# A change to a kernel

A Trainium2 kernel in Tile for eight cores. Each change is traced through the code before it is run; then its result is given, and at the end why.

## The inputs

From the reference program:

~~~python
kernel_name = 'mk_flamingo_gated_d2_seqx_r4_e2530a'
~~~

The reference program's inputs, by name, type and shape, before any split over the cores:

~~~text
x: bfloat16 [8, 112, 256]
ctx_1024: bfloat16 [8, 375, 256]
g_xattn: bfloat16 [2]
g_ffn: bfloat16 [2]
L0_xattn_Wq: bfloat16 [256, 256]
L0_xattn_Wkv: bfloat16 [256, 512]
L0_xattn_Wp: bfloat16 [256, 256]
L0_xattn_bp: bfloat16 [256]
L0_xattn_ln_g: bfloat16 [16]
L0_xattn_ln_b: bfloat16 [16]
L0_ffn_weight: bfloat16 [256, 256]
L0_ffn_aux_weight1: bfloat16 [256, 256]
L0_ffn_aux_weight2: bfloat16 [256, 256]
L0_ffn_bias: bfloat16 [256]
L1_xattn_Wq1: bfloat16 [256, 512]
L1_xattn_Wk1: bfloat16 [256, 512]
L1_xattn_Wv1: bfloat16 [256, 512]
L1_xattn_Wk2: bfloat16 [256, 512]
L1_xattn_Wv2: bfloat16 [256, 512]
L1_xattn_Wo: bfloat16 [512, 256]
L1_xattn_bo: bfloat16 [256]
L1_ffn_gate_w: bfloat16 [8, 256]
L1_ffn_gate_up_proj: bfloat16 [8, 2048, 256]
L1_ffn_down_proj: bfloat16 [8, 256, 1024]
~~~

## The kernel

This version passes the check below.

~~~python
import concourse.bass as bass
from concourse import mybir
BF = mybir.dt.bfloat16
F16 = mybir.dt.float16
F32 = mybir.dt.float32
A = mybir.ActivationFunctionType
OP = mybir.AluOpType
X = mybir.AxisListType.X
GROUP = [list(range(8))]
EPS = 1e-5
ALL = ("core_a", "core_b", "hbm")
T, C = 112, 375
CAP = 384
def input_shard_spec():
    return {
        "x": (ALL, None, None),
        "ctx_1024": (ALL, None, None),
        "L1_ffn_gate_up_proj": (ALL, None, None),
        "L1_ffn_down_proj": (ALL, None, None),
    }
def kernel(tc, ins, outs):
    nc = tc.nc
    out = outs[0]
    with (
        tc.sbuf_pool(name="w", bufs=1) as wp,
        tc.sbuf_pool(name="sb", bufs=1) as sp,
        tc.sbuf_pool(name="rot", bufs=3) as rp,
        tc.psum_pool(name="ps", bufs=1) as pp,
    ):
        n_ps = [0]
        def psum(tag, shape, dt=F32):
            n_ps[0] += 1
            return pp.tile(shape, dt, tag=tag, name=f"{tag}{n_ps[0]}", bufs={"s": 2, "st": 3}.get(tag, 1))
        def sb(name, shape, dt=BF):
            return sp.tile(shape, dt, name=name, tag=name)
        def load(t, src):
            nc.sync.dma_start(out=t, in_=src)
        def rows(key):
            return ins[key].rearrange("(k p) n -> p k n", p=128)
        def wload(key, n):
            t = wp.tile([128, ins[key].shape[0] // 128, n], BF, name=key + "_t", tag=key)
            load(t[:], rows(key))
            return t
        def row(ap):
            return ap.rearrange("(o n) -> o n", o=1)
        ctx_t = sb("ctx_t", [125, 3, 256])
        load(ctx_t[:], ins["ctx_1024"][0].rearrange("(c p) f -> p c f", p=125))
        wk0 = wp.tile([128, 2, 256], BF, name="wk0", tag="wk0")
        load(wk0[:], rows("L0_xattn_Wkv")[:, :, 0:256])
        wq = wload("L0_xattn_Wq", 256)
        x_t = sb("x_t", [T, 256])
        load(x_t[:], ins["x"][0])
        fa1 = wload("L0_ffn_aux_weight1", 256)
        fw = wload("L0_ffn_weight", 256)
        fa2 = wload("L0_ffn_aux_weight2", 256)
        grow = sb("grow", [1, 2, 16])
        load(grow[:, 0, :], row(ins["L0_xattn_ln_g"]))
        load(grow[:, 1, :], row(ins["L0_xattn_ln_b"]))
        wv0 = wp.tile([128, 2, 256], BF, name="wv0", tag="wv0")
        load(wv0[:], rows("L0_xattn_Wkv")[:, :, 256:512])
        gates = sb("gates", [1, 4])
        load(gates[:, 0:2], row(ins["g_xattn"]))
        load(gates[:, 2:4], row(ins["g_ffn"]))
        bias = sb("bias", [1, 3, 256])
        load(bias[:, 0, :], row(ins["L0_xattn_bp"]))
        load(bias[:, 1, :], row(ins["L1_xattn_bo"]))
        load(bias[:, 2, :], row(ins["L0_ffn_bias"]))
        wpj = wload("L0_xattn_Wp", 256)
        wk2 = wload("L1_xattn_Wk2", 512)
        wv2 = wload("L1_xattn_Wv2", 512)
        wq1 = wload("L1_xattn_Wq1", 512)
        wk1 = wload("L1_xattn_Wk1", 512)
        wv1 = wload("L1_xattn_Wv1", 512)
        gun = wp.tile([128, 16, 256], BF, name="gun", tag="gun")
        for z in range(2):
            load(
                gun[:, 8 * z : 8 * z + 8, :],
                ins["L1_ffn_gate_up_proj"][0, 1024 * z : 1024 * (z + 1), :].rearrange("(i p) h -> p i h", p=128),
            )
        wo = wload("L1_xattn_Wo", 256)
        dnn = wp.tile([128, 2, 1024], BF, name="dnn", tag="dnn")
        load(dnn[:], ins["L1_ffn_down_proj"][0].rearrange("(k p) i -> p k i", p=128))
        gw = sb("gw", [8, 256])
        load(gw[:], ins["L1_ffn_gate_w"][:, :])
        order = tc.manual_schedule(
            engines={mybir.EngineType.PE, mybir.EngineType.Activation, mybir.EngineType.DVE}
        )
        order.__enter__()
        pool_order = tc.manual_schedule(engines={mybir.EngineType.Pool})
        pool_order.__enter__()
        ident = sb("ident", [128, 128])
        nc.gpsimd.memset(ident[:], 0.0)
        nc.gpsimd.affine_select(
            out=ident[:], in_=ident[:], compare_op=OP.not_equal, fill=1.0, base=0,
            pattern=[[-1, 128]], channel_multiplier=1,
        )
        nc.scalar.preload_act_table_set("natural_log_exp_and_others")
        epsc = sb("epsc", [128, 1], F32)
        nc.vector.memset(epsc[:], EPS)
        mhalf = sb("mhalf", [128, 1], F32)
        nc.vector.memset(mhalf[:], -0.5)
        ones = sb("ones", [128, 128])
        nc.vector.memset(ones[:], 1.0)
        p_dve = nc.vector.partition_id()
        own = bass.ds(p_dve + 256, 1)
        q_nat = sb("q_nat", [T, 16, 32])
        nc.vector.memset(q_nat[:], 0.0)
        k_nat = sb("k_nat", [125, 3, 16, 32])
        nc.vector.memset(k_nat[:], 0.0)
        nc.vector.memset(k_nat[:, :, :, 16:17], 0.25)
        gro = sb("gro", [1, 2, 4, 32])
        nc.gpsimd.memset(gro[:], 0.0)
        nc.gpsimd.memset(gro[:, 0, :, 16:17], 1.0)
        cen = sb("cen", [128, 2, 256])
        nc.gpsimd.memset(cen[:], -1.0 / 256)
        for k in range(2):
            nc.gpsimd.affine_select(
                out=cen[:, k, :], in_=cen[:, k, :], compare_op=OP.not_equal, fill=1.0 - 1.0 / 256, base=128 * k,
                pattern=[[-1, 256]], channel_multiplier=1,
            )
        def warm_pe(n):
            p = psum("o", [128, 4, 128])
            for _ in range(n):
                nc.tensor.matmul(p[:], ident[:], ident[:].unsqueeze(1).broadcast_to([128, 4, 128]), start=True, stop=True)
        def ln_stats(src, name, on_act=False):
            st = rp.tile([T, 6], F32, tag="ln_st", name=name + "_st")
            nc.vector.bn_stats(st[:], src)
            mv = rp.tile([T, 2], F32, tag="ln_mv", name=name + "_mv")
            nc.vector.bn_aggr(mv[:], st[:])
            rs = rp.tile([T, 1], F32, tag="ln_rs", name=name + "_rs")
            ve = rp.tile([T, 1], F32, tag="ln_ve", name=name + "_ve")
            if on_act:
                nc.scalar.activation(ve[:], mv[:, 1:2], A.Ln, bias=epsc[0:T, :])
                nc.scalar.activation(rs[:], ve[:], A.Exp, scale=-0.5)
            else:
                nc.vector.tensor_scalar_add(ve[:], mv[:, 1:2], EPS)
                nc.gpsimd.tensor_tensor(rs[:], ve[:], mhalf[0:T, :], op=OP.pow)
            return mv, rs
        def transpose2(dst, src, tag="st"):
            p = psum(tag, [128, 2, T], BF)
            for k in range(2):
                nc.tensor.transpose(p[:, k, :], src[:, k * 128 : (k + 1) * 128], ident[0:T, 0:T])
            nc.vector.tensor_copy(dst, p[:])
        def centred_w(key, src, sums, eng0, eng1):
            mu = sb("mu" + key, [128, 2, 16], F32)
            sums.reduce_sum(mu[:], src[:].rearrange("p k (h d) -> p k h d", d=16), axis=X)
            mb = sb("mb" + key, [128, 2, 16])
            eng0.tensor_scalar(mb[:], mu[:], 1.0 / 16, None, op0=OP.mult)
            wc = sb("wc" + key, [128, 2, 16, 16])
            for k, eng in enumerate((eng0, eng1)):
                eng.tensor_tensor(
                    wc[:, k], src[:, k, :].rearrange("p (h d) -> p h d", d=16),
                    mb[:, k, :].unsqueeze(2).broadcast_to([128, 16, 16]), op=OP.subtract,
                )
            return wc
        def sumsq(src_ps, np_, nch, name):
            sq = sb(name + "_sq", [np_, nch, 256], F32)
            nc.scalar.activation(sq[:], src_ps, A.Square)
            ss = sb(name + "_ss", [np_, nch * 16], F32)
            nc.vector.reduce_sum(ss[:], sq[:].rearrange("p c (h d) -> p (c h) d", d=16), axis=X)
            return ss
        def rstd(ss, np_, nch, name):
            ve = sb(name + "_ve", [np_, nch * 16], F32)
            nc.scalar.activation(ve[:], ss[:], A.Ln, bias=epsc[0:np_, :], scale=1.0 / 16)
            rs = sb(name + "_rs", [np_, nch * 16], F32)
            nc.scalar.activation(rs[:], ve[:], A.Exp, scale=-0.5)
            return rs
        def head_scale(dst, src_ps, rs, np_, nch):
            for c in range(nch):
                nc.vector.tensor_tensor(
                    dst[:, c], src_ps[:, c, :].rearrange("p (h d) -> p h d", d=16),
                    rs[:, c * 16 : (c + 1) * 16].unsqueeze(2).broadcast_to([np_, 16, 16]), op=OP.mult,
                )
        ga1T = sb("ga1T", [128, 2, 256])
        fwT = sb("fwT", [128, 2, 256])
        a12 = sb("a12", [128, 2, 256])
        w012 = sb("w012", [128, 2, 256])
        def fold(step, eng, tag="s"):
            p = psum(tag, [128, 2, 256], BF if step == 0 else F32)
            for m in range(2):
                for k in range(2):
                    ms = slice(m * 128, (m + 1) * 128)
                    if step == 0:
                        nc.tensor.transpose(p[:, k, ms], fa1[:, m, k * 128 : (k + 1) * 128], ident[:])
                    elif step == 1:
                        nc.tensor.matmul(p[:, m, :], fw[:, k, ms], cen[:, k, :], start=(k == 0), stop=(k == 1))
                    elif step == 2:
                        nc.tensor.matmul(p[:, m, :], ga1T[:, k, ms], fa2[:, k, :], start=(k == 0), stop=(k == 1))
                    else:
                        nc.tensor.matmul(p[:, m, :], fwT[:, k, ms], a12[:, k, :], start=(k == 0), stop=(k == 1))
            eng((ga1T, fwT, a12, w012)[step][:], p[:])
        warm_pe(2)
        ctxT = sb("ctxT", [128, 2, C])
        for k in range(2):
            pt = psum("st", [128, 3, 128], BF)
            for c in range(3):
                nc.tensor.transpose(pt[:, c, 0:125], ctx_t[:, c, k * 128 : (k + 1) * 128], ident[0:125, 0:125])
            nc.scalar.copy(ctxT[:, k, :].rearrange("p (c f) -> p c f", c=3), pt[:, :, 0:125])
        warm_pe(2)
        fold(0, nc.scalar.copy, "o")
        wkc = centred_w("k", wk0, nc.vector, nc.vector, nc.gpsimd)
        for z in range(2):
            nc.gpsimd.tensor_copy(gro[:, z, :, 0:16], grow[:, z, :].unsqueeze(1).broadcast_to([1, 4, 16]))
        wqc = centred_w("q", wq, nc.vector, nc.gpsimd, nc.gpsimd)
        v0 = sb("v0", [125, 3, 16, 17])
        nc.gpsimd.memset(v0[:, :, :, 16:17], 1.0)
        P0 = [sb(f"P0_{j}", [125, 3, 128]) for j in range(6)]
        P1 = [sb(f"P1_{j}", [125, 4, 128]) for j in range(4)]
        for t in P0 + P1:
            nc.gpsimd.memset(t[:, :, T:128], 0.0)
        identf = sb("identf", [T, T], F32)
        nc.gpsimd.tensor_copy(identf[:], ident[0:T, 0:T])
        ovf = sb("ovf", [T, 8, 256])
        nc.gpsimd.memset(ovf[:], 0.0)
        selTa = sb("selTa", [128, CAP // 128, 8, 128])
        nc.gpsimd.memset(selTa[:, :, :, T:128], 0.0)
        dgw = sb("dgw", [T, 8, 128])
        nc.gpsimd.memset(dgw[:, :, T:128], 0.0)
        slots = sb("slots", [T, 8 * T], F16)
        nc.gpsimd.iota(slots[:], [[1, 8 * T]], base=1, channel_multiplier=0, allow_small_or_imprecise_dtypes=True)
        before = sb("before", [T, T])
        rest = sb("rest", [T, T])
        for t, fill in ((before, 0.0), (rest, 1.0)):
            nc.gpsimd.memset(t[:], 1.0 - fill)
            nc.gpsimd.affine_select(
                out=t[:], in_=t[:], compare_op=OP.is_gt, fill=fill, base=0, pattern=[[1, T]], channel_multiplier=-1,
            )
        mvx, rsx = ln_stats(x_t[:], "lnx", True)
        kpa = psum("s", [125, 2, 256])
        kpb = psum("s", [125, 1, 256])
        for c in range(3):
            for k in range(2):
                nc.tensor.matmul(
                    kpa[:, c, :] if c < 2 else kpb[:, 0, :], ctxT[:, k, c * 125 : (c + 1) * 125],
                    wkc[:, k].rearrange("p h d -> p (h d)"), start=(k == 0), stop=(k == 1),
                )
        xn = sb("xn", [T, 256])
        nc.vector.tensor_scalar(xn[:], x_t[:], mvx[:, 0:1], rsx[:], op0=OP.subtract, op1=OP.mult)
        xnT = sb("xnT", [128, 2, T])
        p = psum("st", [128, 2, T], BF)
        for k in range(2):
            nc.tensor.transpose(p[:, k, :], xn[:, k * 128 : (k + 1) * 128], ident[0:T, 0:T])
        gp = psum("st", [128, 2])
        for z in range(2):
            nc.tensor.matmul(
                gp[:, z : z + 1], gro[:, z].rearrange("p a b -> p (a b)"), ones[0:1, 0:1], start=True, stop=True
            )
        gbk = sb("gbk", [128, 2], F32)
        nc.vector.tensor_copy(gbk[:], gp[:])
        gbq = sb("gbq", [128, 2], F32)
        nc.vector.tensor_scalar_mul(gbq[:], gbk[:], 4.0)
        vpa = psum("o", [125, 2, 256])
        vpb = psum("st", [125, 256])
        for c in range(3):
            for k in range(2):
                nc.tensor.matmul(
                    vpa[:, c, :] if c < 2 else vpb[:], ctxT[:, k, c * 125 : (c + 1) * 125],
                    wv0[:, k, :], start=(k == 0), stop=(k == 1),
                )
        ssa = sumsq(kpa[:], 125, 2, "ka")
        nc.scalar.copy(xnT[:], p[:])
        ssb = sumsq(kpb[:], 125, 1, "kb")
        fold(1, nc.scalar.copy, "st")
        qp = psum("st", [T, 1, 256])
        for k in range(2):
            nc.tensor.matmul(
                qp[:, 0, :], xnT[:, k, :], wqc[:, k].rearrange("p h d -> p (h d)"), start=(k == 0), stop=(k == 1)
            )
        rsa = rstd(ssa, 125, 2, "ka")
        rsb = rstd(ssb, 125, 1, "kb")
        head_scale(k_nat[:, 0:2, :, 0:16], kpa[:], rsa, 125, 2)
        ssq = sumsq(qp[:], T, 1, "q")
        rsq = rstd(ssq, T, 1, "q")
        head_scale(k_nat[:, 2:3, :, 0:16], kpb[:], rsb, 125, 1)
        head_scale(q_nat[:, :, 0:16].unsqueeze(1), qp[:], rsq, T, 1)
        QT = sb("QT", [128, 4, T])
        QM = sb("QM", [128, 4, T])
        KT = sb("KT", [128, 4, C])
        def affine(eng, dst, src, g):
            if eng == "v":
                nc.vector.tensor_scalar(dst, src, g[:, 0:1], g[:, 1:2], op0=OP.mult, op1=OP.add)
            else:
                nc.scalar.activation(dst, src, A.Identity, bias=g[:, 1:2], scale=g[:, 0:1])
        def k_group(i, eng):
            p = psum("st", [128, 3, 128], BF)
            for c in range(3):
                nc.tensor.transpose(
                    p[:, c, 0:125], k_nat[:, c, 4 * i : 4 * i + 4, :].rearrange("p h d -> p (h d)"), ident[0:125, 0:125]
                )
            affine(eng, KT[:, i, :].rearrange("p (c f) -> p c f", c=3), p[:, :, 0:125], gbk)
        def q_group(i):
            return q_nat[:, 4 * i : 4 * i + 4, :].rearrange("p h d -> p (h d)")
        k_group(0, "v")
        qt = psum("st", [128, 4, T], BF)
        for i in range(4):
            nc.tensor.transpose(qt[:, i, :], q_group(i), ident[0:T, 0:T])
        affine("v", QT[:], qt[:], gbq)
        k_group(1, "v")
        pre = nc.scalar.preload_act_table_set("exp_and_others")
        nc.scalar.copy(v0[:, 0:2, :, 0:16], vpa[:].rearrange("p c (h d) -> p c h d", d=16))
        fold(2, nc.scalar.copy, "st")
        nc.scalar.copy(v0[:, 2, :, 0:16], vpb[:].rearrange("p (h d) -> p h d", d=16))
        o0 = psum("o", [128, 16, 17])
        def scores0(g):
            i, jj = g // 2, g % 2
            s = psum("s", [T, 2, 512])
            for j in range(2):
                r = 32 * (2 * jj + j)
                nc.tensor.matmul(
                    s[:, j, 0:C], QT[r : r + 16, i, :], KT[r : r + 16, i, :], start=True, stop=True, tile_position=(r, 0)
                )
            nc.vector.tensor_reduce(q_nat[:, 2 * g : 2 * g + 2, 16], s[:, :, 0:C], axis=X, op=OP.max, negate=True)
        def pv0(h):
            for c in range(3):
                nc.tensor.matmul(o0[:, h, :], P0[h % 6][:, c, :], v0[:, c, h, :], start=(c == 0), stop=(c == 2))
        def shifted0(h0):
            sts = [psum("st", [125, 3, T]) for _ in range(2)]
            for j in range(2):
                for c in range(3):
                    i, r = (h0 + j) // 4, 32 * ((h0 + j) % 4)
                    nc.tensor.matmul(
                        sts[j][:, c, :], KT[r : r + 17, i, c * 125 : (c + 1) * 125], QM[r : r + 17, i, :],
                        start=True, stop=True, tile_position=(r, 0),
                    )
            return sts
        def exp0(h0, sts):
            for j in range(2):
                nc.scalar.activation(P0[(h0 + j) % 6][:, :, 0:T], sts[j][:], A.Exp)
        scores0(0)
        scores0(1)
        k_group(2, "a")
        k_group(3, "a")
        fold(3, nc.scalar.copy, "st")
        scores0(2)
        sb_prev = None
        def query_group(i):
            p = psum("st", [128, T], BF)
            nc.tensor.transpose(p[:], q_group(i), ident[0:T, 0:T])
            affine("a", QM[:, i, :], p[:], gbq)
        query_group(0)
        for i in range(4):
            if i < 3:
                scores0(2 * i + 3)
            if i:
                exp0(4 * i - 2, sb_prev)
            sa = shifted0(4 * i)
            exp0(4 * i, sa)
            if i < 2:
                scores0(2 * i + 4)
            if i:
                pv0(4 * i - 2)
                pv0(4 * i - 1)
            sb_prev = shifted0(4 * i + 2)
            if i < 3:
                query_group(i + 1)
            pv0(4 * i)
            pv0(4 * i + 1)
        exp0(14, sb_prev)
        pv0(14)
        pv0(15)
        guT = wp.tile([128, 2, 2048], BF, name="guT", tag="guT")
        dnT = wp.tile([128, 8, 256], BF, name="dnT", tag="dnT")
        def gu_fill(z, q, eng, tag="s"):
            p = psum(tag, [128, 2, 2, 128], BF)
            for k in range(2):
                for i in range(2):
                    nc.tensor.transpose(p[:, k, i, :], gun[:, 8 * z + 2 * q + i, k * 128 : (k + 1) * 128], ident[:])
            c0 = z * 1024 + q * 256
            eng(guT[:, :, c0 : c0 + 256].rearrange("p k (i f) -> p k i f", i=2), p[:])
        def dn_fill(q, eng, tag="s"):
            p = psum(tag, [128, 2, 256], BF)
            for i in range(2):
                for k in range(2):
                    nc.tensor.transpose(p[:, i, k * 128 : (k + 1) * 128], dnn[:, k, (2 * q + i) * 128 : (2 * q + i + 1) * 128], ident[:])
            eng(dnT[:, 2 * q : 2 * q + 2, :], p[:])
        def k2_fill(i):
            p = psum("s", [128, C])
            for k in range(2):
                nc.tensor.matmul(p[:], wk2[:, k, i * 128 : (i + 1) * 128], ctxT[:, k, :], start=(k == 0), stop=(k == 1))
            nc.scalar.copy(KT1[:, i, 112:487], p[:])
        def v2_fill(c):
            p = psum("s", [125, 512])
            for k in range(2):
                nc.tensor.matmul(p[:], ctxT[:, k, c * 125 : (c + 1) * 125], wv2[:, k, :], start=(k == 0), stop=(k == 1))
            nc.scalar.copy(v1[:, 1 + c, :, 0:64], p[:].rearrange("p (h d) -> p h d", d=64))
        KT1 = sb("KT1", [128, 4, 487])
        hpad = sb("hpad", [128, 2, 125])
        nc.gpsimd.memset(hpad[:, :, 0:13], 0.0)
        PN = [sb(f"PN_{j}", [T, 2, 500]) for j in range(2)]
        for t in PN:
            nc.gpsimd.memset(t[:, :, 0:13], 0.0)
        v1 = sb("v1", [125, 4, 8, 65])
        nc.gpsimd.memset(v1[:, :, :, 64:65], 1.0)
        gp = psum("st", [T, 4])
        nc.tensor.matmul(gp[:], ones[0:1, 0:T], gates[:], start=True, stop=True)
        tg = sb("tg", [T, 4], F32)
        nc.scalar.activation(tg[:], gp[:], A.Tanh)
        rc0 = sb("rc0", [T, 16], F32)
        nc.vector.reciprocal(rc0[:], o0[0:T, :, 16])
        a0 = sb("a0", [T, 256])
        nc.vector.tensor_tensor(
            a0[:].rearrange("p (h d) -> p h d", d=16), o0[0:T, :, 0:16],
            rc0[:].unsqueeze(2).broadcast_to([T, 16, 16]), op=OP.mult,
        )
        a0T = sb("a0T", [128, 2, T])
        transpose2(a0T[:], a0[:])
        pj = psum("st", [T, 256])
        nc.tensor.matmul(pj[:], ones[0:1, 0:T], bias[:, 0, :], start=True, stop=False)
        for k in range(2):
            nc.tensor.matmul(pj[:], a0T[:, k, :], wpj[:, k, :], start=False, stop=(k == 1))
        fbp = psum("s", [T, 256])
        nc.tensor.matmul(fbp[:], ones[0:1, 0:T], bias[:, 2, :], start=True, stop=True)
        fbias = sb("fbias", [T, 256])
        x1b = sb("x1b", [T, 256])
        nc.vector.scalar_tensor_tensor(x1b[:], pj[:], tg[:, 0:1], x_t[:], op0=OP.mult, op1=OP.add)
        _, rs1 = ln_stats(x1b[:], "ln1")
        x1 = sb("x1", [T, 256], F32)
        nc.vector.scalar_tensor_tensor(x1[:], pj[:], tg[:, 0:1], x_t[:], op0=OP.mult, op1=OP.add)
        x1T = sb("x1T", [128, 2, T])
        p = psum("st", [128, 2, T], BF)
        for k in range(2):
            nc.tensor.transpose(p[:, k, :], x1b[:, k * 128 : (k + 1) * 128], ident[0:T, 0:T])
        nc.scalar.copy(x1T[:], p[:])
        nc.scalar.copy(fbias[:], fbp[:])
        k2_fill(0)
        pf = psum("st", [T, 256])
        for k in range(2):
            nc.tensor.matmul(pf[:], x1T[:, k, :], w012[:, k, :], start=(k == 0), stop=(k == 1))
        k2_fill(1)
        th = sb("th", [T, 256], F32)
        nc.vector.scalar_tensor_tensor(th[:], pf[:], rs1[:], fbias[:], op0=OP.mult, op1=OP.add)
        nc.scalar.activation(th[:], th[:], A.Tanh)
        gsum = sb("gsum", [8, 1], F32)
        nc.vector.reduce_sum(gsum[:], gw[:], axis=X)
        gmean = sb("gmean", [8, 1], F32)
        nc.vector.tensor_scalar_mul(gmean[:], gsum[:], 1.0 / 256)
        gwc = sb("gwc", [8, 256], F32)
        nc.vector.tensor_scalar(gwc[:], gw[:], gmean[:], None, op0=OP.subtract)
        tgh = sb("tgh", [T, 1], F32)
        nc.vector.tensor_scalar_mul(tgh[:], tg[:, 3:4], 0.5)
        k2_fill(2)
        k2_fill(3)
        v2_fill(0)
        x2 = sb("x2", [T, 256], F32)
        nc.vector.scalar_tensor_tensor(x2[:], th[:], tg[:, 2:3], x1[:], op0=OP.mult, op1=OP.add)
        mv2, rs2 = ln_stats(x2[:], "ln2")
        v2_fill(1)
        v2_fill(2)
        gu_fill(0, 0, nc.scalar.copy)
        gwcT = sb("gwcT", [128, 2, 8], F32)
        p = psum("st", [128, 2, 8])
        for k in range(2):
            nc.tensor.transpose(p[:, k, :], gwc[:, k * 128 : (k + 1) * 128], identf[0:8, 0:8])
        nc.scalar.copy(gwcT[:], p[:])
        h2 = sb("h2", [T, 256])
        nc.vector.tensor_scalar(h2[:], x2[:], mv2[:, 0:1], rs2[:], op0=OP.subtract, op1=OP.mult)
        transpose2(hpad[:, :, 13:125], h2[:])
        QT1 = sb("QT1", [128, 4, T])
        pq = psum("st", [128, 4, T])
        for i in range(4):
            for k in range(2):
                nc.tensor.matmul(pq[:, i, :], wq1[:, k, i * 128 : (i + 1) * 128], hpad[:, k, 13:125], start=(k == 0), stop=(k == 1))
        pk = psum("st", [128, 4, T])
        for i in range(4):
            for k in range(2):
                nc.tensor.matmul(pk[:, i, :], wk1[:, k, i * 128 : (i + 1) * 128], hpad[:, k, 13:125], start=(k == 0), stop=(k == 1))
        nc.scalar.mul(QT1[:], pq[:], 0.125)
        nc.vector.tensor_copy(KT1[:, :, 0:T], pk[:])
        p = psum("st", [125, 512])
        for k in range(2):
            nc.tensor.matmul(p[:], hpad[:, k, :], wv1[:, k, :], start=(k == 0), stop=(k == 1))
        nc.scalar.copy(v1[:, 0, :, 0:64], p[:].rearrange("p (h d) -> p h d", d=64))
        a1 = sb("a1", [T, 8, 64])
        o1 = {}
        def scores1(i):
            s = psum("s", [T, 2, 512])
            for j in range(2):
                nc.tensor.matmul(
                    s[:, j, 0:487], QT1[64 * j : 64 * j + 64, i, :], KT1[64 * j : 64 * j + 64, i, :],
                    start=True, stop=True, tile_position=(64 * j, 0),
                )
            return s
        def max1(i, s):
            m = rp.tile([T, 2], F32, tag="nm", name=f"nm{i}")
            for j in range(2):
                nc.vector.tensor_reduce(m[:, j : j + 1], s[:, j, 0:487], axis=X, op=OP.max, negate=True)
            return m
        def exp1(i, s, m):
            for j in range(2):
                nc.scalar.activation(PN[i % 2][:, j, 13:500], s[:, j, 0:487], A.Exp, bias=m[:, j : j + 1])
        def tr1(h):
            st = psum("st", [125, 4, T], BF)
            for c in range(4):
                nc.tensor.transpose(st[:, c, :], PN[h // 2 % 2][:, h % 2, 125 * c : 125 * c + 125], ident[0:T, 0:T])
            return st
        def evac1(h, st, eng):
            eng(P1[h % 4][:, :, 0:T], st[:])
        def pv1(h):
            half = h // 4
            if half not in o1:
                o1[half] = psum("o", [128, 4, 65])
            for c in range(4):
                nc.tensor.matmul(o1[half][:, h % 4, :], P1[h % 4][:, c, :], v1[:, c, h, :], start=(c == 0), stop=(c == 3))
            if h % 4 == 3:
                rc = rp.tile([T, 4], F32, tag="rc1", name=f"rc1_{half}")
                nc.vector.reciprocal(rc[:], o1[half][0:T, :, 64])
                nc.vector.tensor_tensor(
                    a1[:, 4 * half : 4 * half + 4, :], o1[half][0:T, :, 0:64],
                    rc[:].unsqueeze(2).broadcast_to([T, 4, 64]), op=OP.mult,
                )
        fills = [(0, 1), (0, 2), (0, 3), (1, 0)]
        def tr_pair(i):
            return [tr1(2 * i + j) for j in range(2)]
        def evac_pair(i, ts):
            for j in range(2):
                evac1(2 * i + j, ts[j], nc.vector.tensor_copy)
        def pv_pair(i):
            pv1(2 * i)
            pv1(2 * i + 1)
        s0, s1 = scores1(0), scores1(1)
        exp1(0, s0, max1(0, s0))
        exp1(1, s1, max1(1, s1))
        s2 = scores1(2)
        m2 = max1(2, s2)
        t = tr_pair(0)
        s3 = scores1(3)
        evac_pair(0, t)
        m3 = max1(3, s3)
        exp1(2, s2, m2)
        t = tr_pair(1)
        pv_pair(0)
        evac_pair(1, t)
        exp1(3, s3, m3)
        t = tr_pair(2)
        pv_pair(1)
        evac_pair(2, t)
        gu_fill(*fills[0], nc.scalar.copy)
        gu_fill(*fills[1], nc.scalar.copy)
        t = tr_pair(3)
        pv_pair(2)
        evac_pair(3, t)
        gu_fill(*fills[2], nc.scalar.copy)
        pv_pair(3)
        gu_fill(*fills[3], nc.scalar.copy)
        silu = nc.scalar.preload_act_table_set("silu_and_others")
        a1T = sb("a1T", [128, 4, T])
        pj = psum("st", [T, 256])
        nc.tensor.matmul(pj[:], ones[0:1, 0:T], bias[:, 1, :], start=True, stop=False)
        gu_fill(1, 1, nc.scalar.copy)
        pa = psum("st", [128, 4, T], BF)
        for i in range(4):
            nc.tensor.transpose(pa[:, i, :], a1[:, 2 * i : 2 * i + 2, :].rearrange("p h d -> p (h d)"), ident[0:T, 0:T])
        nc.vector.tensor_copy(a1T[:], pa[:])
        gu_fill(1, 2, nc.scalar.copy)
        for k in range(4):
            nc.tensor.matmul(pj[:], a1T[:, k, :], wo[:, k, :], start=False, stop=(k == 3))
        warm_pe(3)
        x3 = sb("x3", [T, 256], F32)
        nc.vector.scalar_tensor_tensor(x3[:], pj[:], tg[:, 1:2], x2[:], op0=OP.mult, op1=OP.add)
        x3T = sb("x3T", [128, 2, T], F32)
        p = psum("st", [128, 2, T])
        for k in range(2):
            nc.tensor.transpose(p[:, k, :], x3[:, k * 128 : (k + 1) * 128], identf[:])
        nc.scalar.copy(x3T[:], p[:])
        warm_pe(2)
        mv3, rs3 = ln_stats(x3[:], "ln3")
        lg = psum("st", [T, 8])
        for k in range(2):
            nc.tensor.matmul(lg[:], x3T[:, k, :], gwcT[:, k, :], start=(k == 0), stop=(k == 1))
        pay = sb("pay", [T, 264])
        nc.vector.tensor_scalar(pay[:, 0:256], x3[:], mv3[:, 0:1], rs3[:], op0=OP.subtract, op1=OP.mult)
        m8 = sb("m8", [T, 8], F32)
        nc.vector.max(m8[:], lg[:])
        nc.vector.tensor_scalar(pay[:, 256:264], lg[:], m8[:, 1:2], None, op0=OP.is_ge)
        pool_order.__exit__(None, None, None)
        toks = sb("toks", [T, 8, 264])
        with tc.collective(replica_groups=GROUP, shared_outs=[toks[:]], sems=1) as cc:
            (recv,) = cc.sems
            inc = cc.remote_dma_broadcast_einops(toks[:], pay[:], remote_sem=recv, repeat="R p f -> S p R f")
            cc.wait_inc(recv, inc, acquire=[toks[:]])
        nmid = sb("nmid", [T, 1], F32)
        nc.vector.tensor_scalar(nmid[:], m8[:, 0:1], m8[:, 1:2], -0.5, op0=OP.add, op1=OP.mult)
        nmr = sb("nmr", [T, 1], F32)
        nc.vector.tensor_scalar(nmr[:], nmid[:], rs3[:], None, op0=OP.mult)
        lt = sb("lt", [T, 8], F32)
        nc.scalar.activation(lt[:], lg[:], A.Tanh, bias=nmr[:], scale=rs3[:])
        keep = sb("keep", [T, 8], F32)
        nc.vector.tensor_scalar(keep[:], pay[:, 256:264], tgh[:], None, op0=OP.mult)
        cw = sb("cw", [T, 8], F32)
        warm_pe(2)
        gu_fill(1, 3, nc.scalar.copy)
        for q in range(4):
            dn_fill(q, nc.scalar.copy if q % 2 else nc.vector.tensor_copy)
            if q:
                warm_pe(1)
        incl = sb("incl", [T, 8])
        nc.vector.tensor_tensor_scan(
            incl[:], ones[0:T, 0:8], toks[:, :, own].rearrange("p r o -> p (r o)"), 0.0, op0=OP.mult, op1=OP.add
        )
        ppos = psum("st", [T, 8])
        nc.tensor.matmul(ppos[:], before[:], incl[:], start=True, stop=False)
        nc.tensor.matmul(ppos[:, 1:8], rest[:], incl[:, 0:7], start=False, stop=True)
        pcnt = psum("st", [T, 1])
        nc.tensor.matmul(pcnt[:], ones[0:T, 0:T], incl[:, 7:8], start=True, stop=True)
        posk = sb("posk", [T, 8], F32)
        nc.vector.scalar_tensor_tensor(
            posk[:].unsqueeze(2), ppos[:].unsqueeze(2), 1.0, toks[:, :, own], op0=OP.add, op1=OP.mult
        )
        ysend = [sb(f"ysend{h}", [T, 8, 128]) for h in range(2)]
        cnt = sb("cnt", [1, 1], mybir.dt.int32)
        REGS = [mybir.EngineType.PE, mybir.EngineType.Activation, mybir.EngineType.DVE]
        def expert_pass(key, base, cap, main):
            nch = cap // 128
            hi = [max(0, min(nch, -(-(T * (r + 1) - base) // 128))) for r in range(8)]
            sel = sb("sel" + key, [T, 8, cap])
            xs = [psum("s", [128, 512]) for _ in range(2)]
            ranks = [r for r in range(7, -1, -1) if hi[r]]
            for r in ranks:
                n = 128 * hi[r]
                nc.vector.tensor_scalar(
                    sel[:, r, 0:n], slots[:, base : base + n], posk[:, r : r + 1], None, op0=OP.is_equal
                )
                for k in range(2):
                    nc.tensor.matmul(
                        xs[k][:, 0:n], toks[:, r, k * 128 : (k + 1) * 128], sel[:, r, 0:n],
                        start=(r == ranks[0]), stop=(r == ranks[-1]),
                    )
            xg = [sb(f"xg{k}{key}", [128, cap]) for k in range(2)]
            nc.scalar.copy(xg[0][:], xs[0][:, 0:cap])
            nc.vector.tensor_copy(xg[1][:], xs[1][:, 0:cap])
            if main:
                nc.vector.scalar_tensor_tensor(cw[:], lt[:], 1.0, keep[:], op0=OP.add, op1=OP.mult)
                count = nc.values_load(cnt[:], engines=REGS, min_val=0, max_val=8 * T)
                with tc.If(count > CAP):
                    expert_pass("b", CAP, 8 * T - CAP, False)
            selT = selTa if main else sb("selT" + key, [128, nch, 8, 128])
            def turn(c):
                p = psum("o", [128, 8, T], BF)
                lo = min(r for r in ranks if hi[r] > c)
                for r in range(lo, 8):
                    nc.tensor.transpose(p[:, r, :], sel[:, r, 128 * c : 128 * c + 128], ident[0:T, 0:T])
                def evac():
                    mid = max(lo + 1, 5)
                    nc.scalar.copy(selT[:, c, lo:mid, 0:T], p[:, lo:mid, :])
                    if mid < 8:
                        nc.vector.tensor_copy(selT[:, c, mid:8, 0:T], p[:, mid:8, :])
                return evac
            turned = turn(0)
            act = sb("act" + key, [128, 8, cap])
            for it in range(8):
                gt = psum("s", [128, 512])
                up = psum("st", [128, 512])
                for z, dst in enumerate((gt, up)):
                    for k in range(2):
                        nc.tensor.matmul(
                            dst[:, 0:cap], guT[:, k, z * 1024 + it * 128 : z * 1024 + (it + 1) * 128], xg[k][:],
                            start=(k == 0), stop=(k == 1),
                        )
                sg = rp.tile([128, 512], BF, tag="sg", name=f"sg{key}_{it}")
                nc.scalar.activation(sg[:, 0:cap], gt[:, 0:cap], A.Silu)
                nc.vector.tensor_tensor(act[:, it, :], up[:, 0:cap], sg[:, 0:cap], op=OP.mult)
                if it % 2 and it // 2 < nch:
                    turned = turn(it // 2 + 1) if it // 2 + 1 < nch else None
                elif it // 2 < nch:
                    turned()
                if main:
                    nc.vector.tensor_scalar(dgw[:, it, 0:T], ident[0:T, 0:T], cw[:, it : it + 1], None, op0=OP.mult)
            ys = sb("ys" + key, [128, nch, 256])
            def down(c, y, its):
                for it in its:
                    nc.tensor.matmul(
                        y[:], act[:, it, 128 * c : 128 * c + 128], dnT[:, it, :], start=(it == 0), stop=(it == 7)
                    )
                if 7 in its:
                    (nc.vector.tensor_copy if c % 2 else nc.scalar.copy)(ys[:, c, :], y[:])
            y0, y1 = psum("st", [128, 256]), psum("st", [128, 256])
            down(0, y0, range(7))
            down(1, y1, range(7))
            down(0, y0, [7])
            down(1, y1, [7])
            for c in range(2, nch):
                down(c, psum("st", [128, 256]), range(8))
            if not main:
                for r in sorted(ranks):
                    y = psum("st", [T, 256])
                    for c in range(hi[r]):
                        nc.tensor.matmul(y[:], selT[:, c, r, 0:T], ys[:, c, :], start=(c == 0), stop=(c == hi[r] - 1))
                    nc.vector.tensor_copy(ovf[:, r, :], y[:])
                return
            for h in range(2):
                hs = slice(128 * h, 128 * h + 128)
                for r0 in range(0, 8, 2):
                    y = psum("st", [128, 2, 128])
                    for r in (r0, r0 + 1):
                        for c in range(hi[r]):
                            nc.tensor.matmul(
                                y[:, r - r0, :], selT[:, c, r, :], ys[:, c, hs], start=(c == 0), stop=(c == hi[r] - 1)
                            )
                    if T * (r0 + 2) <= CAP:
                        nc.scalar.copy(ysend[h][:, r0 : r0 + 2, :], y[0:T])
                    else:
                        nc.vector.tensor_tensor(ysend[h][:, r0 : r0 + 2, :], y[0:T], ovf[:, r0 : r0 + 2, hs], op=OP.add)
        nc.vector.tensor_copy(cnt[:], pcnt[0:1, :])
        expert_pass("a", 0, CAP, True)
        yrecv = [sb(f"yrecv{h}", [T, 8, 128]) for h in range(2)]
        with tc.collective(replica_groups=GROUP, shared_outs=[t[:] for t in yrecv], sems=2) as cc:
            incs = [
                cc.remote_dma_broadcast_einops(t[:], f[:], remote_sem=sem, rearrange="R P S F -> S P R F")
                for t, f, sem in zip(yrecv, ysend, cc.sems)
            ]
            for t, sem, inc in zip(yrecv, cc.sems, incs):
                cc.wait_inc(sem, inc, acquire=[t[:]])
        fin = [sb(f"fin{h}", [T, 128]) for h in range(2)]
        full = sb("full", [T, 8, 256])
        halves = [full[:, :, 128 * h : 128 * h + 128] for h in range(2)]
        for h in range(2):
            warm_pe(2 + h)
            yo = psum("st", [128, 128])
            for e in range(8):
                nc.tensor.matmul(yo[:], dgw[:, e, :], yrecv[h][:, e, :], start=(e == 0), stop=(e == 7))
            nc.vector.tensor_tensor(fin[h][:], yo[0:T], x3[:, 128 * h : 128 * h + 128], op=OP.add)
        with tc.collective(replica_groups=GROUP, shared_outs=halves, sems=2) as cc:
            incs = [
                cc.remote_dma_broadcast_einops(t, f[:], remote_sem=sem, repeat="R p f -> S p R f")
                for t, f, sem in zip(halves, fin, cc.sems)
            ]
            for t, sem, inc in zip(halves, cc.sems, incs):
                cc.wait_inc(sem, inc, acquire=[t])
        nc.sync.dma_start(out=out[:, :, :].rearrange("r p f -> p r f"), in_=full[:])
        order.__exit__(None, None, None)
~~~

## The check

Each version is built for the chip and then run in the instruction-level simulator with its race detector on. The run must end, and the outputs must be finite and agree with the reference within bounds. A version can fail by a data race, a semaphore race, a deadlock, NaN or inf, wrong values, a read of memory that it has not written, or a refusal by the build. The simulator fills memory that was never written with NaN and refuses most reads of bytes that still belong to an earlier tile. Tile gives a tile its slot at its first write; tiles of one tag take their slots in the order in which the code first writes them, while other ready work may be reordered; a deadlock over slots is found when the kernel is built. The race detector takes semaphore waits and drains, with what follows from them, as order. Queue order serves between TensorE's matmuls and transposes, except in the row-tile case below; on another engine it does not order a compute instruction's write after an earlier compute instruction's read, whatever the distance. It also counts as data races, when nothing orders them, two engines on one PSUM bank and 32-partition quadrant, reads included; two matmuls from different row tiles of one tiling mode into one bank and quadrant; and two Pool instructions in which different Q7 cores both read or both write the same 16 partitions, the cores being counted from each operand's start partition. A wait on an engine's compute instruction covers its earlier compute instructions. Most reads of SBUF or PSUM bytes last written under another tensor's name are refused, padding included.

## Change 1, to the kernel above

~~~diff
--- before.py
+++ after.py
@@ -630,9 +630,6 @@
             nc.vector.tensor_copy(xg[1][:], xs[1][:, 0:cap])
             if main:
                 nc.vector.scalar_tensor_tensor(cw[:], lt[:], 1.0, keep[:], op0=OP.add, op1=OP.mult)
-                count = nc.values_load(cnt[:], engines=REGS, min_val=0, max_val=8 * T)
-                with tc.If(count > CAP):
-                    expert_pass("b", CAP, 8 * T - CAP, False)
             selT = selTa if main else sb("selT" + key, [128, nch, 8, 128])
             def turn(c):
                 p = psum("o", [128, 8, T], BF)
@@ -671,15 +668,23 @@
                     nc.tensor.matmul(
                         y[:], act[:, it, 128 * c : 128 * c + 128], dnT[:, it, :], start=(it == 0), stop=(it == 7)
                     )
-                if 7 in its:
-                    (nc.vector.tensor_copy if c % 2 else nc.scalar.copy)(ys[:, c, :], y[:])
+            def down_evac(c, y):
+                (nc.vector.tensor_copy if c % 2 else nc.scalar.copy)(ys[:, c, :], y[:])
             y0, y1 = psum("st", [128, 256]), psum("st", [128, 256])
             down(0, y0, range(7))
             down(1, y1, range(7))
             down(0, y0, [7])
             down(1, y1, [7])
+            down_evac(0, y0)
+            down_evac(1, y1)
             for c in range(2, nch):
-                down(c, psum("st", [128, 256]), range(8))
+                y = psum("st", [128, 256])
+                down(c, y, range(8))
+                if c == 2 and main:
+                    count = nc.values_load(cnt[:], engines=REGS, min_val=0, max_val=8 * T)
+                    with tc.If(count > CAP):
+                        expert_pass("b", CAP, 8 * T - CAP, False)
+                down_evac(c, y)
             if not main:
                 for r in sorted(ranks):
                     y = psum("st", [T, 256])
@@ -687,19 +692,30 @@
                         nc.tensor.matmul(y[:], selT[:, c, r, 0:T], ys[:, c, :], start=(c == 0), stop=(c == hi[r] - 1))
                     nc.vector.tensor_copy(ovf[:, r, :], y[:])
                 return
-            for h in range(2):
-                hs = slice(128 * h, 128 * h + 128)
-                for r0 in range(0, 8, 2):
-                    y = psum("st", [128, 2, 128])
-                    for r in (r0, r0 + 1):
-                        for c in range(hi[r]):
+            def back(h, y, r0, cs):
+                for r in (r0, r0 + 1):
+                    for c in cs:
+                        if c < hi[r]:
                             nc.tensor.matmul(
-                                y[:, r - r0, :], selT[:, c, r, :], ys[:, c, hs], start=(c == 0), stop=(c == hi[r] - 1)
+                                y[:, r - r0, :], selT[:, c, r, :], ys[:, c, 128 * h : 128 * h + 128],
+                                start=(c == 0), stop=(c == hi[r] - 1),
                             )
-                    if T * (r0 + 2) <= CAP:
-                        nc.scalar.copy(ysend[h][:, r0 : r0 + 2, :], y[0:T])
-                    else:
-                        nc.vector.tensor_tensor(ysend[h][:, r0 : r0 + 2, :], y[0:T], ovf[:, r0 : r0 + 2, hs], op=OP.add)
+            def back_evac(h, y, r0):
+                dst = ysend[h][:, r0 : r0 + 2, :]
+                if T * (r0 + 2) <= CAP:
+                    nc.scalar.copy(dst, y[0:T])
+                else:
+                    nc.vector.tensor_tensor(dst, y[0:T], ovf[:, r0 : r0 + 2, 128 * h : 128 * h + 128], op=OP.add)
+            first = [(r0, psum("st", [128, 2, 128])) for r0 in (0, 2, 4)]
+            for r0, y in first:
+                back(0, y, r0, range(nch - 1))
+            for r0, y in first:
+                back(0, y, r0, [nch - 1])
+                back_evac(0, y, r0)
+            for h, r0 in [(0, 6)] + [(1, r0) for r0 in (0, 2, 4, 6)]:
+                y = psum("st", [128, 2, 128])
+                back(h, y, r0, range(nch))
+                back_evac(h, y, r0)
         nc.vector.tensor_copy(cnt[:], pcnt[0:1, :])
         expert_pass("a", 0, CAP, True)
         yrecv = [sb(f"yrecv{h}", [T, 8, 128]) for h in range(2)]
~~~

### Trace

**Step 1. The diff, hunk by hunk.**
- Hunk 1 removes `values_load` and the `tc.If(count > CAP)` block from just after the `xg` copies.
- Hunk 2 splits the evacuation off `down` into `down_evac(c, y)`. The load and the If now sit between the c = 2 down matmuls and their copy. This touches PSUM tag "st" (3 slots) and `ys`, `cnt`, `ovf`.
- Hunk 3 replaces the h/r0 loop. `first` holds three "st" tiles [128, 2, 128] F32 for r0 = 0, 2, 4 of h = 0. Chunks 0 and 1 of each are multiplied first, then chunk 2, then the copy. The other five tiles go one by one.

**Step 2. The sizes.** In the main pass `cap` = 384 and `nch` = 3. `hi[r]` = min(3, ceil(112(r+1)/128)): r = 0 gives 112/128, so 1; r = 1 gives 224/128, so 2; r = 2 gives 336/128, so 3; r = 3 to 7 give 3. The overflow pass has `cap` = 512 and `nch` = 4. A [128, 2, 128] F32 tile is 1 KiB per partition, so its two rank columns share one bank.

**Step 3. Does the moved If starve a PSUM tag?** At the If, `y` for c = 2 is written and not yet copied, so it holds one "st" slot across the block. `y0` and `y1` have their `down_evac` calls earlier in the code, so two slots come free. Inside, pass "b" takes one "st" tile per `up`, each read by the `act` product, then `y0` and `y1` together, which is two. Both are copied by `down_evac` before its c = 2 tile. The c = 2 and 3 tiles and the eight `ovf` tiles go one at a time. The peak is 1 + 2 = 3 slots. Slots come from a free pool, so the held one need not be the next in turn. Nothing in "b" waits for the outer `y`.

"s" and "o": the main pass's `gt` tiles are finished by it = 7, and the last `turned()` runs at it = 4, since `turn(2)` is called at it = 3. Both tags are free when "b" starts. No cycle is seen.

**Step 4. Are the moved reads and writes in order?** `cnt` is written by `nc.vector.tensor_copy(cnt[:], pcnt[0:1, :])` before `expert_pass("a", ...)`, ahead of the load. Pass "b" reads `toks`, `posk`, `slots`, `guT` and `dnT`, all written earlier, and uses its own `sel`, `xg`, `act`, `ys` and `selT` names with key "b". `ovf` is zeroed by the Pool memset and read only in `back_evac`, after the If. The inner call has `main` False, so `if c == 2 and main` does not recurse. These places are sound.

**Step 5. `down` without its copy.** `y0` gets its 0..6, then `y1` gets its 0..6, then each gets 7. Each is a separate "st" tile, hence a separate bank, and each holds one accumulation group. The start of `y1` clears bits only in its own bank. `down_evac(0, y0)` reads after the stop matmul. For c = 2 the copy goes to ScalarE after the If, and `ys[:, 2, :]` is read only by the chunk-2 `back` calls that follow. The move changes no value.

**Step 6. Three live tiles in `first`.** r0 = 0, 2 and 4 first-write three "st" tiles. The tiles of `down` are all copied by earlier code, so the slots come free without waiting on anything later. The r0 = 6 tile waits for one `back_evac`, which is also earlier. No deadlock follows. Each tile has its own bank, so a copy from one does not meet matmuls into another.

**Step 7. Does the split keep each sum inside its bank?** The lines are
`back(0, y, r0, range(nch - 1))`, then `back(0, y, r0, [nch - 1])`, with `start=(c == 0), stop=(c == hi[r] - 1)`.

r0 = 0: rank 0 does c = 0 with start and stop. Rank 1 does c = 0 with start and c = 1 with stop. The second call has c = 2, and `c < hi[r]` is false for both. Both groups were closed in turn, so this tile is right.

r0 = 2, first call: rank 2 writes columns 0..127 with c = 0 (start) and c = 1 (no start). Its group stays open, because its stop is at c = 2. Then rank 3 writes columns 128..255 with c = 0 and start=True. The Trainium skill's PSUM page says that a first matmul clears the written-bits, not the data, over the whole 2 KiB bank on the quadrants it writes. Both ranks write all 128 partitions (`selT[:, c, r, :]` has 128 columns), so all four quadrants are cleared, rank 2's columns included. Rank 3's c = 1 then adds to its own columns.

r0 = 2, second call: rank 2 does c = 2 with start=False. Its bits are clear, so the product overwrites the sum of chunks 0 and 1. Rank 3's c = 2 finds its bits set and adds correctly. The removed loop finished all chunks of r0 before starting r0 + 1, so the clear fell on a closed group.

r0 = 4 goes the same way: rank 5's start clears rank 4's bits, and rank 4 keeps only chunk 2.

**Step 8. How much is lost?** Positions run over ranks in order through `incl`, `before` and `rest`. The gate keeps two of eight experts, so an expert has on average about 224 of 896 tokens, and rank 2's lie near positions 56 to 84, in chunk 0. Rank 4's lie near 112 to 140, in chunks 0 and 1. Chunk 2 holds positions 257 to 384, whose one-hot columns are mostly zero for these ranks. So `ysend[0][:, 2, :]` and `ysend[0][:, 4, :]` become about zero: the expert output of two ranks in feature columns 0..127. Every core as expert does the same, so the gated sum `yo` for h = 0 on ranks 2 and 4 loses nearly all its terms. The values stay finite.

**Step 9. Could this be hidden or met as another fault?** The size depends on `tgh`, half the tanh of a gate input whose values are not printed; a very small gate would hide the loss. No race arises here, since all the matmuls are TensorE in queue order without row tiles. The remaining five tiles, (0, 6) and h = 1, run `range(nch)` rank by rank and are right.

**Step 10. Weighing.** The If move holds on the printed lines. The fault in step 7 occurs on every schedule; the simulator follows the written-bits. The forecast is finite, wrong outputs for ranks 2 and 4 in the first 128 columns.

Verdict before the run: it gives wrong values (chance of passing: 4 in 100).

### Result

The version deadlocked.

~~~text
concourse.bass_interp.DeadlockException: Deadlock detected!
Tile st134_1191 (needed by I-1159, BassTileConditionalBlock from kernel.py::685) is waiting for a slot of tag 'st' of pool 'ps' (bufs=3); only 1 of that tag's slots is held (by st129_1138), but this control-flow block can't start until as many are free as its body uses.
If the tiles on a line above must be live at the same time, raise bufs= for their tag or give some of them another tag.
Core 0, ins I-1347, InstTensorCopy from kernel.py::672 deadlocked waiting for instruction I-1159, BassTileConditionalBlock from kernel.py::685 to start in instruction I-1347
Core 0, ins I-1351, InstMatmult from kernel.py::699 deadlocked waiting for instruction I-1342, InstMatmult from kernel.py::692 to start in instruction I-1351
Core 0, ins I-1351, InstMatmult from kernel.py::699 deadlocked waiting for instruction I-1159, BassTileConditionalBlock from kernel.py::685 to start in instruction I-1351
Core 0, ins I-1352, InstMatmult from kernel.py::699 deadlocked waiting for instruction I-1351, InstMatmult from kernel.py::699 to start in instruction I-1352
Core 0, ins I-1352, InstMatmult from kernel.py::699 deadlocked waiting for instruction I-1342, InstMatmult from kernel.py::692 to start in instruction I-1352
Core 0, ins I-1353, InstMatmult from kernel.py::699 deadlocked waiting for instruction I-1352, InstMatmult from kernel.py::699 to start in instruction I-1353
Core 0, ins I-1354, InstMatmult from kernel.py::699 deadlocked waiting for instruction I-1351, Inst
~~~

## Trying a fix

The message says that the block at line 685 cannot start until as many "st" slots are free as its body uses; st129_1138 holds one of three. Its body uses all three: `y0`, `y1` and further "st" tiles are written in it. The held tile is the outer c = 2 `y`, whose copy, I-1347 at line 672, waits for the block because `down_evac(c, y)` follows the If. Moving the If between `down` and that copy closed the cycle. The list is cut. A repair can copy `y` first; "s" and "o" are used by the body too, so moving `y` to one of them is no escape. The deadlock hid step 7's fault: rank r0 + 1's start clears rank r0's open sum. Only the bank's first matmul may start.

~~~diff
--- before.py
+++ after.py
@@ -681,9 +681,9 @@
                 y = psum("st", [128, 256])
                 down(c, y, range(8))
+                down_evac(c, y)
                 if c == 2 and main:
                     count = nc.values_load(cnt[:], engines=REGS, min_val=0, max_val=8 * T)
                     with tc.If(count > CAP):
                         expert_pass("b", CAP, 8 * T - CAP, False)
-                down_evac(c, y)
             if not main:
                 for r in sorted(ranks):
@@ -699,5 +699,5 @@
                             nc.tensor.matmul(
                                 y[:, r - r0, :], selT[:, c, r, :], ys[:, c, 128 * h : 128 * h + 128],
-                                start=(c == 0), stop=(c == hi[r] - 1),
+                                start=(c == 0 and r == r0), stop=(c == hi[r] - 1),
                             )
             def back_evac(h, y, r0):
~~~

All three outer "st" tiles are now copied before the If, so its body finds three free slots. In `back`, rank r0's chunk 0 clears the bank once; rank r0 + 1's chunk 0 finds clear bits and overwrites, and every later chunk adds. The five unsplit tiles keep the same order. The remaining risks are a rule against a group without its own start and another resource held across the block; neither is visible in the printed code. Chance of passing: 86 in 100.

The patched version stopped with an error in the simulator.

~~~text
concourse.bass_interp.WorkerFailure: Worker process crashed during simulation: 1 (exit code 1), 2 (exit code 1), 3 (exit code 1), 4 (exit code 1), 5 (exit code 1), 6 (exit code 1), 7 (exit code 1), 8 (exit code 1)
Worker 1 raised RuntimeError: I-1352: start=False matmul into st161_1348 outside an open accumulation group in that PSUM bank (none started, already stopped, or the data belongs to another group): missing start=True?
(The other workers' errors are in this exception's `raised`, and on stderr.)
~~~

### A second try, on top of the first

The deadlock is gone: the run now reaches the matmuls after the If. The first patch's flags fell short. I-1352 has `start=False` outside an open group in its bank. In tile r0 = 0, rank 0 has `hi` 1, so its chunk 0 both starts and stops. The next matmul, likely I-1352, is rank 1's chunk 0, to which `r == r0` gave start=False. Each rank therefore gets its own start back, as in the kernel, but not while its neighbour's group is open in that bank. The chunk split must then run one rank deep: rank r0's chunks 0 and 1 in the first loop, its chunk 2 in the second, and only then rank r0 + 1 whole. The three banks still overlap, as `y0` and `y1` do.

~~~diff
--- before.py
+++ after.py
@@ -693,11 +693,11 @@
                     nc.vector.tensor_copy(ovf[:, r, :], y[:])
                 return
-            def back(h, y, r0, cs):
-                for r in (r0, r0 + 1):
+            def back(h, y, r0, cs, js=(0, 1)):
+                for r in [r0 + j for j in js]:
                     for c in cs:
                         if c < hi[r]:
                             nc.tensor.matmul(
                                 y[:, r - r0, :], selT[:, c, r, :], ys[:, c, 128 * h : 128 * h + 128],
-                                start=(c == 0 and r == r0), stop=(c == hi[r] - 1),
+                                start=(c == 0), stop=(c == hi[r] - 1),
                             )
             def back_evac(h, y, r0):
@@ -709,7 +709,8 @@
             first = [(r0, psum("st", [128, 2, 128])) for r0 in (0, 2, 4)]
             for r0, y in first:
-                back(0, y, r0, range(nch - 1))
+                back(0, y, r0, range(nch - 1), [0])
             for r0, y in first:
-                back(0, y, r0, [nch - 1])
+                back(0, y, r0, [nch - 1], [0])
+                back(0, y, r0, range(nch), [1])
                 back_evac(0, y, r0)
             for h, r0 in [(0, 6)] + [(1, r0) for r0 in (0, 2, 4, 6)]:
~~~

Every group now starts with its own flag and stops before its bank neighbour starts, so no open sum is cleared and no matmul falls outside a group. Rank 0 stops in the first loop, and the second skips its chunk 2. Ranks 2 and 4 stay open only while other banks are written. Each rank still receives each chunk once, and three "st" tiles remain live. A later fault that the error hid is the main risk left. Chance of passing: 93 in 100.

The patched version passed the check.

The pass confirms that copying `y` before the If frees the block. No run tested the sum's split alone, and the patched version was not run on a chip. Both faults are cured. Given up are the late c = 2 copy and the early chunks of ranks 1, 3 and 5. The first try's "Only the bank's first matmul may start" is false: rank r0 + 1 may start once r0 has stopped. "must then run one rank deep" is too strong: rank 1 could run whole in the first loop.

## Why change 1 failed

The first message gives the rule: a Tile If starts only when as many slots of a tag are free as its body uses. Before the change the If followed the `xg` copies, and `ppos` and `pcnt` had been read by code before it, so no "st" tile was live across it.

The second rule comes from the second message: as it puts it, a `start=False` matmul outside an open accumulation group in its bank is an error in the simulator. The Trainium skill's PSUM page allows one start per bank with later groups on disjoint columns, but the check refused the first try's form of it, in which rank 0's group had already stopped when rank 1 began without a start. The removed loop closed each rank's group before the next start.

The trace in hindsight. Step 3 visited the right place and closed it wrongly. It put the peak at "1 + 2 = 3 slots" and said "Slots come from a free pool, so the held one need not be the next in turn". That treats the body's tiles as claiming slots one by one, while the If is scheduled as one unit and must find its slots free at the start. Nor is the two that step 3 gives the body the number that counts: with one slot held and two free the block could not start, so the body's use is three, and the sum is four. "Nothing in "b" waits for the outer `y`" misses that the block itself waits for the slot that `y` holds. Step 3 also counts eight `ovf` tiles: with base 384, `hi` is positive only for ranks 3 to 7, so five.

Step 6's "the slots come free" fails as well, since the copy of the c = 2 tile never runs. Step 10's "The If move holds" falls with it, and so does the verdict of wrong values.

Step 7's fault is real by the skill's account of `first_mm`, but was not run with its flags, since the failing version was never built and the first try had already changed them. The patched version lacks it: rank `r0` finishes its last chunk before rank `r0 + 1` starts.

To carry over. When a Tile If is moved between a tile's write and its last read, and `tc.manual_schedule` keeps that read behind the If, check that the tag has the body's whole slot use free besides the held tile, or copy the held tile before the If, since the block starts only when as many slots are free as its body uses. When sums that share a PSUM bank and quadrant are split, close each group before another matmul with `start=True` falls in that bank and quadrant.
